# Combine stage: a new split of the low-part work between the Pool and Vector engines, with deeper look-ahead

A Trainium2 kernel in raw Bass, reviewed for correctness before it was run.

## The reference

~~~python
import numpy as np
import jax
import jax.numpy as jnp
def _softmax(x, axis=-1):
    return jax.nn.softmax(x, axis=axis)
def _gelu(x):
    return jax.nn.gelu(x, approximate=True)
def _silu(x):
    return jax.nn.silu(x)
def _sigmoid(x):
    return jax.nn.sigmoid(x)
def _layernorm(x, axis=-1, eps=1e-05):
    m = jnp.mean(x, axis=axis, keepdims=True)
    v = jnp.var(x, axis=axis, keepdims=True)
    return (x - m) / jnp.sqrt(v + eps)
def _scatter_add(tgt, idx, src, axis=0):
    return tgt.at[idx].add(src)
def _segment_sum(src, seg, n):
    return jax.ops.segment_sum(src, seg, n)
kernel_name = 'mk_macaron_d1_jaxref_r4_5ff95c'
def setup_inputs(seed: int=0):
    np.random.seed(seed)
    _w = jnp.asarray
    def _L0_attn_setup():
        import jax, jax.numpy as jnp
        import numpy as np
        CHUNK = 32
        key = jax.random.key(seed)
        ks = jax.random.split(key, 7)
        B, T, D = (4, 2048, 256)
        s = 1.0 / np.sqrt(D)
        return {'x': jax.random.normal(ks[0], (B, T, D), jnp.float32), 'W_q': jax.random.normal(ks[1], (D, D), jnp.float32) * s, 'W_k': jax.random.normal(ks[2], (D, D), jnp.float32) * s, 'W_v': jax.random.normal(ks[3], (D, D), jnp.float32) * s, 'W_g': jax.random.normal(ks[4], (D, D), jnp.float32) * s, 'W_o': jax.random.normal(ks[5], (D, D), jnp.float32) * s, 'log_decay': jax.random.normal(ks[6], (D,), jnp.float32) * 0.1}
    _L0_attn_in = _L0_attn_setup()
    def _L0_ffn_setup():
        import jax, jax.numpy as jnp
        import numpy as np
        B, N, D = (4, 1024, 256)
        E, S, F = (16, 64, 512)
        DO = 256
        EPS = 1e-05
        def _layernorm(x, g, b):
            mu = jnp.mean(x, axis=-1, keepdims=True)
            var = jnp.mean(jnp.square(x - mu), axis=-1, keepdims=True)
            return (x - mu) * jax.lax.rsqrt(var + EPS) * g + b
        key = jax.random.key(seed)
        ks = jax.random.split(key, 8)
        d = {'x': jax.random.normal(ks[0], (B, N, D), dtype=jnp.float32), 'norm_g': jnp.ones((D,), jnp.float32), 'norm_b': jnp.zeros((D,), jnp.float32), 'slot_g': jnp.ones((D,), jnp.float32), 'slot_b': jnp.zeros((D,), jnp.float32), 'scale': jnp.ones((1,), jnp.float32), 'slot_embeds': jax.random.normal(ks[1], (E, S, D), jnp.float32) / np.sqrt(D), 'Wg': jax.random.normal(ks[2], (E, D, F), jnp.float32) * np.sqrt(2.0 / (D + F)), 'bg': jnp.zeros((E, F), jnp.float32), 'Wu': jax.random.normal(ks[3], (E, D, F), jnp.float32) * np.sqrt(2.0 / (D + F)), 'bu': jnp.zeros((E, F), jnp.float32), 'Wd': jax.random.normal(ks[4], (E, F, DO), jnp.float32) * np.sqrt(2.0 / (F + DO)), 'bd': jnp.zeros((E, DO), jnp.float32)}
        return d
    _L0_ffn_in = _L0_ffn_setup()
    _d = {'L0_attn_x': _L0_attn_in['x'], 'L0_attn_W_q': _L0_attn_in['W_q'], 'L0_attn_W_k': _L0_attn_in['W_k'], 'L0_attn_W_v': _L0_attn_in['W_v'], 'L0_attn_W_g': _L0_attn_in['W_g'], 'L0_attn_W_o': _L0_attn_in['W_o'], 'L0_attn_log_decay': _L0_attn_in['log_decay'], 'L0_ffn_norm_g': _L0_ffn_in['norm_g'], 'L0_ffn_norm_b': _L0_ffn_in['norm_b'], 'L0_ffn_slot_g': _L0_ffn_in['slot_g'], 'L0_ffn_slot_b': _L0_ffn_in['slot_b'], 'L0_ffn_scale': _L0_ffn_in['scale'], 'L0_ffn_slot_embeds': _L0_ffn_in['slot_embeds'], 'L0_ffn_Wg': _L0_ffn_in['Wg'], 'L0_ffn_bg': _L0_ffn_in['bg'], 'L0_ffn_Wu': _L0_ffn_in['Wu'], 'L0_ffn_bu': _L0_ffn_in['bu'], 'L0_ffn_Wd': _L0_ffn_in['Wd'], 'L0_ffn_bd': _L0_ffn_in['bd']}
    _x0 = _d['L0_attn_x']
    _d['L0_attn_x'] = jax.random.normal(jax.random.fold_in(jax.random.key(seed), 1), (4, 2048, 256), dtype=_x0.dtype)
    del _x0
    return _d
def reference(L0_attn_x, L0_attn_W_q, L0_attn_W_k, L0_attn_W_v, L0_attn_W_g, L0_attn_W_o, L0_attn_log_decay, L0_ffn_norm_g, L0_ffn_norm_b, L0_ffn_slot_g, L0_ffn_slot_b, L0_ffn_scale, L0_ffn_slot_embeds, L0_ffn_Wg, L0_ffn_bg, L0_ffn_Wu, L0_ffn_bu, L0_ffn_Wd, L0_ffn_bd):
    def _L0_attn_ref(x, W_q, W_k, W_v, W_g, W_o, log_decay):
        import jax, jax.numpy as jnp
        import numpy as np
        CHUNK = 32
        B, T, D = x.shape
        C = CHUNK
        nc = T // C
        Q = x @ W_q.T
        K = x @ W_k.T
        V = x @ W_v.T
        decay = jax.lax.stop_gradient(jax.nn.sigmoid(log_decay[0]))
        pos = jnp.arange(C, dtype=x.dtype)
        diff = pos[:, None] - pos[None, :]
        mask = jnp.where(diff >= 0, decay ** diff, jnp.zeros((), x.dtype))
        Qc = Q.reshape(B, nc, C, D)
        Kc = K.reshape(B, nc, C, D)
        Vc = V.reshape(B, nc, C, D)
        S = jnp.einsum('bncd,bnkd->bnck', Qc, Kc) * mask
        O = jnp.einsum('bnck,bnkd->bncd', S, Vc).reshape(B, T, D)
        gate = jax.nn.sigmoid(x @ W_g.T)
        out = gate * O @ W_o.T + x
        return out
    def _L0_ffn_ref(x, norm_g, norm_b, slot_g, slot_b, scale, slot_embeds, Wg, bg, Wu, bu, Wd, bd):
        import jax, jax.numpy as jnp
        import numpy as np
        B, N, D = (4, 1024, 256)
        E, S, F = (16, 64, 512)
        DO = 256
        EPS = 1e-05
        def _layernorm(x, g, b):
            mu = jnp.mean(x, axis=-1, keepdims=True)
            var = jnp.mean(jnp.square(x - mu), axis=-1, keepdims=True)
            return (x - mu) * jax.lax.rsqrt(var + EPS) * g + b
        x = _layernorm(x, norm_g, norm_b)
        se = _layernorm(slot_embeds, slot_g, slot_b) * scale
        logits = jnp.einsum('bnd,esd->bnes', x, se)
        dispatch = jax.nn.softmax(logits, axis=1)
        combine = jax.nn.softmax(logits.reshape(x.shape[0], x.shape[1], -1), axis=-1)
        slots = jnp.einsum('bnd,bnes->besd', x, dispatch)
        gate = jax.nn.gelu(jnp.einsum('besd,edf->besf', slots, Wg) + bg[None, :, None, :], approximate=False)
        up = jnp.einsum('besd,edf->besf', slots, Wu) + bu[None, :, None, :]
        eout = jnp.einsum('besf,efo->beso', gate * up, Wd) + bd[None, :, None, :]
        eout = eout.reshape(eout.shape[0], -1, eout.shape[-1])
        return jnp.einsum('bns,bso->bno', combine, eout)
    x = L0_attn_x
    x = x + 0.5 * _L0_ffn_ref(_layernorm(x, axis=-1), L0_ffn_norm_g, L0_ffn_norm_b, L0_ffn_slot_g, L0_ffn_slot_b, L0_ffn_scale, L0_ffn_slot_embeds, L0_ffn_Wg, L0_ffn_bg, L0_ffn_Wu, L0_ffn_bu, L0_ffn_Wd, L0_ffn_bd)
    x = x + _L0_attn_ref(_layernorm(x, axis=-1), L0_attn_W_q, L0_attn_W_k, L0_attn_W_v, L0_attn_W_g, L0_attn_W_o, L0_attn_log_decay)
    x = x + 0.5 * _L0_ffn_ref(_layernorm(x, axis=-1), L0_ffn_norm_g, L0_ffn_norm_b, L0_ffn_slot_g, L0_ffn_slot_b, L0_ffn_scale, L0_ffn_slot_embeds, L0_ffn_Wg, L0_ffn_bg, L0_ffn_Wu, L0_ffn_bu, L0_ffn_Wd, L0_ffn_bd)
    return x
_drawn_inputs = setup_inputs
def setup_inputs(seed=0):
    import zlib
    import numpy as np
    out = dict(_drawn_inputs(seed))
    spreads = {'L0_ffn_norm_g': (1.0, 0.2),
     'L0_ffn_norm_b': (0.0, 0.1),
     'L0_ffn_slot_g': (1.0, 0.2),
     'L0_ffn_slot_b': (0.0, 0.1),
     'L0_ffn_bg': (0.0, 0.1),
     'L0_ffn_bu': (0.0, 0.1),
     'L0_ffn_bd': (0.0, 0.1)}
    factors = {}
    for name, (base, spread) in spreads.items():
        noise = np.random.default_rng([zlib.crc32(name.encode()), seed]).standard_normal(out[name].shape)
        drawn = base * np.exp(spread * noise) if base else spread * noise
        out[name] = jnp.asarray(drawn.astype(out[name].dtype))
    for name, factor in factors.items():
        out[name] = (out[name] * factor).astype(out[name].dtype)
    return out
~~~

## The kernel before

This version passed the check below.

Parts that the change does not touch are left out, as marked.

~~~python
from contextlib import ExitStack
import concourse.bass as bass
from concourse import mybir
F32 = mybir.dt.float32
F32R = mybir.dt.float32r
ALU = mybir.AluOpType
ACT = mybir.ActivationFunctionType
AX_X = mybir.AxisListType.X
P = 128
B, T, D = 4, 2048, 256
E, S, F = 16, 64, 512
CHUNK = 32
EPS = 1e-5
KD = D // P
KF = F // P
SL = E * S
NSC = SL // P
GT = 4
GN = GT * P
NG = T // GN
BANK = 512
HB = SL // BANK
DMA = 16
class Scope:
# ... lines 25 to 27 left out
    def sb(self, name, shape, dt=F32):
        return self.ctx.enter_context(self.nc.sbuf_tensor(self.tag + name, shape, dt))
    def ps(self, name, shape):
        return self.ctx.enter_context(self.nc.psum_tensor(self.tag + name, shape, F32))
    def sem(self, name):
        self.sems.append(self.nc.alloc_semaphore(self.tag + name))
# ... lines 34 to 46 left out
def setup_stage(nc, c, prm):
    with ExitStack() as ctx:
# ... lines 49 to 62 left out
        LOADS = 8 + 2 * KD
# ... lines 64 to 152 left out
def route_stage(nc, c, tag, x_in, slots, neg_row_max, logits_dram, xn_dram):
    with ExitStack() as ctx:
# ... lines 155 to 183 left out
        slot_max = al.sem("slot_max")
        exp_done, e_tr, e_hi_done, e_lo_done = (al.sem(n) for n in ("exp_done", "e_tr", "e_hi_done", "e_lo_done"))
        xs_hi_done, xs_done, dispatched = (al.sem(n) for n in ("xs_hi_done", "xs_done", "dispatched"))
        tsum_done, inv_done, diag_done = (al.sem(n) for n in ("tsum_done", "inv_done", "diag_done"))
        inv_mm, inv_out = al.sem("inv_mm"), al.sem("inv_out")
        block = ctx.enter_context(nc.Block())
        LAST = B * NG - 1
        HALF = NSC // 2
# ... lines 192 to 197 left out
        def exp_of(g, fill):
            return et if fill else lt[:, g, :, :]
        def exists(b, g, ahead):
            return not isinstance(b, int) or b * NG + g + ahead <= LAST
        @block.sync
        def _(sp):
# ... lines 204 to 220 left out
            def emit(b, fill, drain):
                for g in range(NG):
# ... lines 223 to 226 left out
                    if fill and not drain and g == NG - 1:
                        sp.wait_ge(xn_stored[0], DMA)
                        sp.dma_start(xback[0][:, :, :], xn_dram[0]).then_inc(xback_loaded[0], DMA)
                    if fill and exists(b, g, 3):
                        sp.wait_ge(xT_tr, KD * (i + 2))
                        sp.wait_ge(xn_stored[par], DMA * ((i + 1) // 2 + 1))
                        load_x(i + 3, par)
                    if fill and exists(b, g, 2):
                        store_xn(i + 2, g % 2)
                    if fill:
# ... lines 237 to 244 left out
        def _(pool):
# ... lines 246 to 260 left out
            def emit(b, fill, drain):
                for g in range(NG):
                    i = b * NG + g
                    if fill and exists(b, g, 2):
                        norm_scale(i + 2, g % 2)
                        normalize(i + 2, g % 2)
            batches(pool, emit)
        @block.vector
        def _(dve):
# ... lines 270 to 299 left out
            def negative_max(b, i, j, h, drain):
                dve.wait_ge(slot_max, HALF * i + 2 * (h + 1))
                if drain:
                    dve.wait_ge(exp_done, NSC * (j + 1))
                half = slice(h * HALF, (h + 1) * HALF)
                dve.tensor_reduce(neg_max[:, half], gmax[:, half, :], AX_X, ALU.max, negate=True).then_inc(max_done, 1)
# ... lines 306 to 331 left out
            def emit(b, fill, drain):
                for g in range(NG):
                    i = b * NG + g
                    j = i - NG
                    def maxima(pair):
                        if fill:
# ... lines 338 to 343 left out
                            if pair == 3:
                                over_chunks_max(g, i, 4)
                                if g < NG - 1:
                                    max_over_tokens(b, g, i, pair)
                    nxt2 = fill and exists(b, g, 2)
                    def tile(t):
                        if drain:
# ... lines 351 to 353 left out
                    if fill and not drain and g > 0:
                        row_max(g - 1, b, i - 1)
                    if fill and exists(b, g, 1):
                        for k in range(KD):
                            transposed_lo(i + 1, (g + 1) % 2, k)
# ... lines 359 to 364 left out
                    if drain and g == NG - 1:
                        dve.wait_ge(exp_done, NSC * (j + 1))
                        dve.tensor_reduce(tsum[:, :], gsum[:, :, :], AX_X, ALU.add).then_inc(tsum_done, 1)
                        dve.wait_ge(tsum_done, 1 + b)
# ... lines 369 to 395 left out
        def _(act):
# ... lines 397 to 399 left out
            def logits_out(b, g, i, sc, drain):
                act.wait_ge(logit_mm, NSC * i + sc + 1)
                if drain:
                    act.wait_ge(exp_done, NSC * (i - NG) + sc + 1)
                    act.wait_ge(lt_stored[g], DMA * b)
                act.activation(lt[:, g, sc, :], ps_l[sc % 2][:, :], ACT.Identity,
                               bias=c["slot_shift"][:, sc:sc + 1]).then_inc(logit_out, 1)
            def exponentials(g, fill, chunks):
                for sc in chunks:
                    act.activation(exp_of(g, fill)[:, sc, :], lt[:, g, sc, :], ACT.Exp, bias=neg_max[:, sc:sc + 1],
                                   accum_out=gsum[:, sc, g:g + 1]).then_inc(exp_done, 1)
            act.sem_inc(inv_out, 1)
            for k in range(KD):
                transposed_hi(0, 0, k)
            def emit(b, fill, drain):
                for g in range(NG):
# ... lines 416 to 424 left out
                    if fill:
                        logits_out(b, g, i, 0, drain)
                        if late:
                            logits_out(b, g, i, 1, drain)
                    if fill and exists(b, g, 1):
                        for k in range(KD):
                            transposed_hi(i + 1, (g + 1) % 2, k)
# ... lines 432 to 459 left out
                    if fill and g == NG - 1:
                        act.wait_ge(tsum_done, 1 + b)
                        act.wait_ge(e_tr, 1 + HB * GT * b * NG)
                        more = exists(b, g, 1)
                        if not more:
                            act.wait_ge(lt_stored[0], DMA * B)
# ... lines 466 to 477 left out
        def _(pe):
# ... lines 479 to 529 left out
            def emit(b, fill, drain):
                for g in range(NG):
# ... lines 532 to 534 left out
                    mm = (lambda sc: logits(i, g % 2, sc, begin)) if fill else (lambda sc: None)
                    nxt = fill and exists(b, g, 1)
                    late = fill and not drain and g > 0
                    mm(0)
                    if late:
                        transpose_row_max(i - 1)
                        mm(1)
                    if nxt:
                        pe.wait_ge(xT_lo_done, KD * (i + 1))
                        if not begin:
# ... lines 545 to 553 left out
                    if drain and (fill or g == 0):
                        pe.wait_ge(exp_done, NSC * (j + 1))
                        if nxt:
                            pe.wait_ge(xT_lo_done, KD * (i + 2))
                        else:
# ... lines 559 to 565 left out
                    for t in range(GT):
                        if drain:
# ... lines 568 to 576 left out
                            elif not fill:
                                pe.wait_ge(exp_done, NSC * (j + 2))
                                transpose_exp(j + 1, g + 1, 0, False)
                            dispatch(b, g, j, t)
                        if t < NSC - 5:
                            mm(5 + t)
                    if fill and (drain or g == NG - 1):
                        if nxt:
                            pe.wait_ge(xT_lo_done, KD * (i + 2))
                        if drain and g == NG - 1:
# ... lines 587 to 589 left out
def expert_stage(nc, c, tag, prm, slots, eout, neg_row_max, max_rows_dram):
    with ExitStack() as ctx:
# ... lines 592 to 599 left out
        R = B * S
# ... lines 601 to 660 left out
                                       ALU.subtract).then_inc(up_lo, 1)
                    if not first:
                        pool.wait_ge(down_mm, e - 1)
                    pool_wait(pool, c, down_loaded[q], DMA * (pair + 1))
                    pool.tensor_scalar(hi["d"][q][:, :, :], raw["d"][q][:, :, :], 1.0, 0.0, ALU.mult, ALU.add).then_inc(down_hi, 1)
                    pool.wait_ge(down_hi, e + 1)
                    pool.tensor_tensor(lo["d"][q][:, :, :], raw["d"][q][:, :, :], rd(hi["d"][q][:, :, :]),
                                       ALU.subtract).then_inc(down_lo, 1)
            pairs(pool, emit)
        @block.scalar
        def _(act):
            def weights_hi(e, pair, q, first):
                act.wait_ge(gate_up_loaded[q], 2 * DMA * (pair + 1))
                if not first:
                    act.wait_ge(hidden_mm, KF * (e - 1))
                for n in "gu":
                    act.activation(hi[n][q][:, :, :], raw[n][q][:, :, :], ACT.Copy).then_inc(gate_up_hi, 1)
                act.activation(in_hi[q][:, :, :].rearrange("p k (b s) -> p k b s", s=S), slots[:, :, e, :, :],
                               ACT.Copy).then_inc(in_hi_done, 1)
            nrm = neg_row_max[:, :, :, :].rearrange("p b g t -> p (b g t)")
            act.activation(max_parts[:, 0, :], nrm, ACT.Copy).then_inc(max_hi_done, 1)
            weights_hi(0, 0, 0, True)
            act.wait_ge(max_tr, 1)
            act.activation(max_rows[:, :], ps_m[:, 0:P], ACT.Copy).then_inc(max_out, 1)
            def emit(pair, first, last):
                for q in range(2):
                    e = 2 * pair + q
                    if not (last and q == 1):
                        weights_hi(e + 1, pair + q, 1 - q, first and q == 0)
                    for f in range(KF):
                        act.wait_ge(hidden_mm, KF * e + f + 1)
                        if f == 0 and not first:
                            act.wait_ge(h_lo_done, e - 1)
                        act.activation(gel[q][:, f, :], ps_h[f][:, 0:R], ACT.Gelu,
                                       bias=c["biases"][:, bass.ds(e * KF + f, 1)]).then_inc(gelu_done, 1)
                    act.wait_ge(hidden_out, KF * (e + 1))
                    if not first:
                        act.wait_ge(down_mm, e - 1)
                    act.activation(h_hi[q][:, :, :], gel[q][:, :, :], ACT.Copy).then_inc(h_hi_done, 1)
            emit(0, True, False)
            with act.Fori(1, E // 2 - 1) as pair:
                emit(pair, False, False)
            emit(E // 2 - 1, False, True)
        @block.vector
        def _(dve):
            def parts_lo(e, q):
                dve.wait_ge(gate_up_hi, 2 * e + 1)
                dve.tensor_tensor(lo["g"][q][:, :, :], raw["g"][q][:, :, :], rd(hi["g"][q][:, :, :]),
                                  ALU.subtract).then_inc(gate_lo, 1)
                dve.wait_ge(in_hi_done, e + 1)
                for k in range(KD):
                    last = dve.tensor_tensor(in_lo[q][:, k, :].rearrange("p (b s) -> p b s", s=S), slots[:, k, e, :, :],
                                             rd(in_hi[q][:, k, :]).rearrange("p (b s) -> p b s", s=S), ALU.subtract)
                last.then_inc(in_lo_done, 1)
            def rows_out(e, pair, q):
                dve.wait_ge(down_mm, e + 1)
                dve.wait_ge(bd_loaded[q], DMA * (pair + 1))
                for b in range(B):
                    half = slice((b % 2) * S, (b % 2) * S + S)
                    dve.tensor_tensor(eout[q * S:(q + 1) * S, b, pair, :], ps_o[q][half, (b // 2) * D:(b // 2 + 1) * D],
                                      bd[q][half, :], ALU.add).then_inc(eout_done, 1)
            dve.sem_inc(eout_done, 1)
            dve.wait_ge(max_hi_done, 1)
            dve.tensor_tensor(max_parts[:, 1, :], neg_row_max[:, :, :, :].rearrange("p b g t -> p (b g t)"),
                              rd(max_parts[:, 0, :]), ALU.subtract).then_inc(max_lo_done, 1)
            parts_lo(0, 0)
            def emit(pair, first, last):
                for q in range(2):
                    e = 2 * pair + q
                    if not (last and q == 1):
                        parts_lo(e + 1, 1 - q)
                    for f in range(KF):
                        dve.wait_ge(gelu_done, KF * e + f + 1)
                        dve.scalar_tensor_tensor(out=gel[q][:, f, :], in0=ps_h[f][:, R:2 * R],
                                                 scalar=c["biases"][:, bass.ds(E * KF + e * KF + f, 1)],
                                                 in1=gel[q][:, f, :], op0=ALU.add, op1=ALU.mult).then_inc(hidden_out, 1)
                    dve.wait_ge(h_hi_done, e + 1)
                    dve.tensor_tensor(h_lo[q][:, :, :], gel[q][:, :, :], rd(h_hi[q][:, :, :]), ALU.subtract).then_inc(h_lo_done, 1)
                    if not (first and q == 0):
                        rows_out(e - 1, pair - 1 + q, 1 - q)
            emit(0, True, False)
            with dve.Fori(1, E // 2 - 1) as pair:
                emit(pair, False, False)
            emit(E // 2 - 1, False, True)
            rows_out(E - 1, E // 2 - 1, 1)
        @block.tensor
        def _(pe):
            def hidden(e, q, first):
                pe.wait_ge(gate_lo, e + 1)
                pe.wait_ge(up_lo, e + 1)
                pe.wait_ge(in_lo_done, e + 1)
                for f in range(KF):
                    if not (first and q == 0):
                        pe.wait_ge(hidden_out, KF * (e - 1) + f + 1)
                    cols = slice(f * P, (f + 1) * P)
                    for i, n in enumerate("gu"):
                        out = ps_h[f][:, i * R:(i + 1) * R]
                        for k in range(KD):
                            pe.matmul(out, hi[n][q][:, k, cols], in_hi[q][:, k, :], start=k == 0, stop=False)
                            pe.matmul(out, hi[n][q][:, k, cols], in_lo[q][:, k, :], start=False, stop=False)
                            mm = pe.matmul(out, lo[n][q][:, k, cols], in_hi[q][:, k, :], start=False, stop=k == KD - 1)
                    mm.then_inc(hidden_mm, 1)
            def down(e, q, first):
                pe.wait_ge(h_lo_done, e + 1)
                pe.wait_ge(down_lo, e + 1)
                if not first:
                    pe.wait_ge(eout_done, 1 + B * (e - 1))
                for r in range(R // P):
                    out, rows = ps_o[q][:, r * D:(r + 1) * D], slice(r * P, (r + 1) * P)
                    for f in range(KF):
                        pe.matmul(out, h_hi[q][:, f, rows], hi["d"][q][:, f, :], start=f == 0, stop=False)
                        pe.matmul(out, h_hi[q][:, f, rows], lo["d"][q][:, f, :], start=False, stop=False)
                        mm = pe.matmul(out, h_lo[q][:, f, rows], hi["d"][q][:, f, :], start=False, stop=f == KF - 1)
                mm.then_inc(down_mm, 1)
            pe.wait_ge(max_hi_done, 1)
            pe.wait_ge(max_lo_done, 1)
            pe.transpose(ps_m[:, 0:P], rd(max_parts[:, :, :]).rearrange("p h n -> p (h n)"), c["ident"][:, :]).then_inc(max_tr, 1)
            hidden(0, 0, True)
            hidden(1, 1, True)
            down(0, 0, True)
            with pe.Fori(1, E // 2) as pair:
                hidden(2 * pair, 0, False)
                down(2 * pair - 1, 1, False)
                hidden(2 * pair + 1, 1, False)
                down(2 * pair, 0, False)
            down(E - 1, 1, False)
def combine_stage(nc, c, tag, x_in, x_out, logits_dram, max_rows_dram, eout):
    NT = T // P
    W = 2 * D + 2
    LO = D + 2
    BY_POOL = (1, 3, 5, 7)
    BY_DVE = tuple(sc for sc in range(NSC) if sc not in BY_POOL)
    TAIL = 5
    AHEAD = 6
    with ExitStack() as ctx:
        al = Scope(nc, ctx, tag)
        lt = [al.sb(f"lt{i}", [P, NSC, GN]) for i in range(2)]
        e_hi, e_lo = al.sb("e_hi", [P, NSC, GN], F32R), al.sb("e_lo", [P, NSC, GN], F32R)
        xin = [al.sb(f"xin{i}", [P, GT, D]) for i in range(2)]
        xout = [al.sb(f"xout{i}", [P, GT, D]) for i in range(2)]
        eo = al.sb("eo", [P, 2, NSC, W], F32R)
        max_rows = [al.sb(f"max_rows{i}", [P, GN], F32R) for i in range(2)]
        ones = al.sb("ones", [P, P], F32R)
        half_inv = [al.sb(f"half_inv{t}", [P, 1]) for t in range(GT)]
        ps_r = [al.ps(f"ps_r{i}", [P, BANK]) for i in range(2)]
        ps_e = [al.ps(f"ps_e{i}", [P, BANK]) for i in range(2)]
        ps_y = [al.ps(f"ps_y{t}", [P, BANK]) for t in range(GT)]
        lt_loaded = [[al.sem(f"lt_loaded{i}{h}") for h in range(2)] for i in range(2)]
        rows_loaded = [al.sem(f"rows_loaded{i}") for i in range(2)]
        x_loaded = [al.sem(f"x_loaded{i}") for i in range(2)]
        stored = [al.sem(f"stored{i}") for i in range(2)]
        names = ("zeroed", "max_mm", "shifted", "exp_done", "hi_done", "lo_by_dve", "lo_by_pool",
                 "inv_done", "chunk_used", "mixed", "finished", "twos_done", "eo_hi_done", "eo_lo_done")
        (zeroed, max_mm, shifted, exp_done, hi_done, lo_by_dve, lo_by_pool,
         inv_done, chunk_used, mixed, finished, twos_done, eo_hi_done, eo_lo_done) = (al.sem(n) for n in names)
        block = ctx.enter_context(nc.Block())
        LAST = B * NG - 1
        def batches(eng, emit):
            emit(0)
            with eng.Fori(1, B - 1) as b:
                emit(b)
            emit(B - 1)
        def exists(b, g, ahead):
            return not isinstance(b, int) or b * NG + g + ahead <= LAST
        def known(b, g):
            return b * NG + g if isinstance(b, int) else B * NG
        @block.sync
        def _(sp):
            x_g = x_in.rearrange("b (g p t) d -> (b g) p t d", g=NG, t=GT)
            y_g = x_out.rearrange("b (g p t) d -> (b g) p t d", g=NG, t=GT)
            def load_logits(n, par, h):
                half = slice(h * NSC // 2, (h + 1) * NSC // 2)
                sp.dma_start(lt[par][:, half, :], logits_dram[n][:, half, :]).then_inc(lt_loaded[par][h], DMA)
            def load_max_rows(n, par):
                sp.dma_start(rd(max_rows[par][0:2, :]), max_rows_dram[:, n, :]).then_inc(rows_loaded[par], DMA)
            def load_x(n, par):
                sp.dma_start(xin[par][:, :, :], x_g[n]).then_inc(x_loaded[par], DMA)
            def store(n, par):
                sp.wait_ge(finished, GT * (n + 1))
                sp.dma_start(y_g[n], xout[par][:, :, :]).then_inc(stored[par], DMA)
            load_logits(0, 0, 0)
            sp.wait_ge(zeroed, 2)
            load_max_rows(0, 0)
            load_logits(0, 0, 1)
            load_max_rows(1, 1)
            load_x(0, 0)
            load_logits(1, 1, 0)
            load_logits(1, 1, 1)
            load_x(1, 1)
            def emit(b):
                for g in range(NG):
                    i = b * NG + g
                    if known(b, g) >= 1:
                        store(i - 1, (g + 1) % 2)
                        if exists(b, g, 1):
                            load_x(i + 1, (g + 1) % 2)
                    if exists(b, g, 2):
                        sp.wait_ge(max_mm, i + 1)
                        load_max_rows(i + 2, g % 2)
                        for h in range(2):
                            sp.wait_ge(lo_by_pool, len(BY_POOL) * i + (h + 1) * len(BY_POOL) // 2)
                            load_logits(i + 2, g % 2, h)
            batches(sp, emit)
            store(LAST, 1)
            for s in stored:
                sp.wait_ge(s, B * NG // 2 * DMA)
        @block.gpsimd
        def _(pool):
            def lo_part(n, par, sc):
                pool.wait_ge(hi_done, NSC * n + sc + 1)
                pool.tensor_tensor(e_lo[:, sc, :], lt[par][:, sc, :], rd(e_hi[:, sc, :]),
                                   ALU.subtract).then_inc(lo_by_pool, 1)
            def slot_out_lo(b, par, sc):
                pool.wait_ge(eo_hi_done, NSC * b + sc + 1)
                pool.tensor_tensor(eo[:, par, sc, LO:W], eout[:, b, sc, :], rd(eo[:, par, sc, 0:D]),
                                   ALU.subtract).then_inc(eo_lo_done, 1)
            for par in range(2):
                pool.memset(rd(max_rows[par][:, :]), 0.0).then_inc(zeroed, 1)
            pool.memset(rd(ones[:, :]), 1.0).then_inc(twos_done, 1)
            pool.memset(rd(eo[:, :, :, D:LO]), 2.0).then_inc(twos_done, 1)
            def emit(b):
                for g in range(NG):
                    i = b * NG + g
                    for m, sc in enumerate(BY_POOL):
                        lo_part(i, g % 2, sc)
                        if exists(b, 0, NG) and m < NSC // NG:
                            slot_out_lo(b + 1, (b + 1) % 2, NSC // NG * g + m)
            batches(pool, emit)
        @block.vector
        def _(dve):
            def shift(n, par, sc):
                if sc == 0:
                    dve.wait_ge(max_mm, n + 1)
                if sc % (NSC // 2) == 0:
                    dve.wait_ge(lt_loaded[par][sc // (NSC // 2)], DMA * (n // 2 + 1))
                dve.tensor_tensor(lt[par][:, sc, :], lt[par][:, sc, :], ps_r[par][:, :], ALU.add).then_inc(shifted, 1)
            def lo_part(n, par, sc):
                dve.wait_ge(hi_done, NSC * n + sc + 1)
                dve.tensor_tensor(e_lo[:, sc, :], ps_e[BY_DVE.index(sc) % 2][:, :], rd(e_hi[:, sc, :]),
                                  ALU.subtract).then_inc(lo_by_dve, 1)
            def finish(n, par, t, first):
                dve.wait_ge(mixed, GT * n + t + 1)
                dve.reciprocal(half_inv[t][:, :], ps_y[t][:, D:D + 1]).then_inc(inv_done, 1)
                if t == 0:
                    dve.wait_ge(x_loaded[par], DMA * (n // 2 + 1))
                    if not first:
                        dve.wait_ge(stored[par], DMA * (n // 2))
                dve.wait_ge(inv_done, GT * n + t + 1)
                dve.scalar_tensor_tensor(out=xout[par][:, t, :], in0=ps_y[t][:, 0:D], scalar=half_inv[t][:, :],
                                         in1=xin[par][:, t, :], op0=ALU.mult, op1=ALU.add).then_inc(finished, 1)
            for sc in range(AHEAD):
                shift(0, 0, sc)
            for sc in range(NSC):
                dve.wait_ge(eo_hi_done, sc + 1)
                dve.tensor_tensor(eo[:, 0, sc, LO:W], eout[:, 0, sc, :], rd(eo[:, 0, sc, 0:D]), ALU.subtract)\
                   .then_inc(eo_lo_done, 1)
            lo_part(0, 0, 0)
            def emit(b):
                for g in range(NG):
                    i = b * NG + g
                    n = known(b, g)
                    for sc in range(NSC):
                        nxt = (sc + AHEAD) // NSC
                        if exists(b, g, nxt):
                            shift(i + nxt, (g + nxt) % 2, (sc + AHEAD) % NSC)
                        nxt = (sc + 2) // NSC
                        if exists(b, g, nxt) and (sc + 2) % NSC in BY_DVE:
                            lo_part(i + nxt, (g + nxt) % 2, (sc + 2) % NSC)
                        if sc >= NSC - 2:
                            for t in range(1) if sc == NSC - 2 else range(1, GT):
                                finish(i, g % 2, t, n < 2)
            batches(dve, emit)
        @block.scalar
        def _(act):
            def slot_out_hi(b, par, sc):
                act.activation(eo[:, par, sc, 0:D], eout[:, b, sc, :], ACT.Copy).then_inc(eo_hi_done, 1)
            def exponential(n, par, sc, first):
                act.wait_ge(shifted, NSC * n + sc + 1)
                if sc in BY_DVE:
                    k = BY_DVE.index(sc)
                    if not (first and k < 2):
                        act.wait_ge(lo_by_dve, len(BY_DVE) * n + k - 1)
                    act.activation(ps_e[k % 2][:, :], lt[par][:, sc, :], ACT.Exp).then_inc(exp_done, 1)
                else:
                    act.activation(lt[par][:, sc, :], lt[par][:, sc, :], ACT.Exp).then_inc(exp_done, 1)
            def hi_part(n, par, sc, first):
                act.wait_ge(exp_done, NSC * n + sc + 1)
                if not first:
                    if sc < TAIL:
                        act.wait_ge(chunk_used, TAIL * (n - 1) + sc + 1)
                    else:
                        act.wait_ge(mixed, GT * n)
                src = ps_e[BY_DVE.index(sc) % 2][:, :] if sc in BY_DVE else lt[par][:, sc, :]
                act.activation(e_hi[:, sc, :], src, ACT.Copy).then_inc(hi_done, 1)
            for sc in range(NSC):
                slot_out_hi(0, 0, sc)
            exponential(0, 0, 0, True)
            def emit(b):
                for g in range(NG):
                    i = b * NG + g
                    for sc in range(NSC):
                        nxt = (sc + 1) // NSC
                        if exists(b, g, nxt):
                            exponential(i + nxt, (g + nxt) % 2, (sc + 1) % NSC, known(b, g) + nxt == 0)
                        hi_part(i, g % 2, sc, known(b, g) == 0)
                        if exists(b, 0, NG) and sc % (NSC // 2) == NSC // 2 - 1:
                            if g == 0 and sc < NSC // 2 and known(b, g) > 0:
                                act.wait_ge(mixed, NT * b)
                            slot_out_hi(b + 1, (b + 1) % 2, NSC // NG * g + sc // (NSC // 2))
            batches(act, emit)
        @block.tensor
        def _(pe):
            def spread_max(n, par, first):
                pe.wait_ge(rows_loaded[par], DMA * (n // 2 + 1))
                if not first:
                    pe.wait_ge(shifted, NSC * (n - 1))
                pe.matmul(ps_r[par][:, :], ones[:, :], max_rows[par][:, :], start=True, stop=True).then_inc(max_mm, 1)
            def by_hi(n, bpar, t, sc):
                tile = slice(t * P, (t + 1) * P)
                pe.matmul(ps_y[t][:, 0:LO], e_hi[:, sc, tile], eo[:, bpar, sc, 0:LO], start=sc == 0, stop=False)
                return pe.matmul(ps_y[t][:, 0:D], e_hi[:, sc, tile], eo[:, bpar, sc, LO:W], start=False, stop=False)
            def by_lo(n, bpar, t, sc):
                tile = slice(t * P, (t + 1) * P)
                return pe.matmul(ps_y[t][:, 0:LO], e_lo[:, sc, tile], eo[:, bpar, sc, 0:LO], start=False, stop=sc == NSC - 1)
            def lo_ready(n, sc):
                if sc in BY_POOL:
                    pe.wait_ge(lo_by_pool, len(BY_POOL) * n + BY_POOL.index(sc) + 1)
                else:
                    pe.wait_ge(lo_by_dve, len(BY_DVE) * n + BY_DVE.index(sc) + 1)
            pe.wait_ge(twos_done, 2)
            spread_max(0, 0, True)
            spread_max(1, 1, True)
            def emit(b):
                for g in range(NG):
                    i = b * NG + g
                    bpar = b % 2
                    if g == 0:
                        pe.wait_ge(eo_lo_done, NSC * (b + 1))
                    for sc in range(TAIL + 1):
                        pe.wait_ge(hi_done, NSC * i + sc + 1)
                        for t in range(GT):
                            if sc == 0 and known(b, g) > 0:
                                pe.wait_ge(finished, GT * (i - 1) + t + 1)
                            by_hi(i, bpar, t, sc)
                        if sc >= 1:
                            lo_ready(i, sc - 1)
                            for t in range(GT):
                                mm = by_lo(i, bpar, t, sc - 1)
                            mm.then_inc(chunk_used, 1)
                    if exists(b, g, 2):
                        spread_max(i + 2, g % 2, False)
                    for t in range(GT):
                        for sc in range(TAIL + 1, NSC):
                            if t == 0:
                                pe.wait_ge(hi_done, NSC * i + sc + 1)
                            by_hi(i, bpar, t, sc)
                        for sc in range(TAIL, NSC):
                            if t == 0:
                                lo_ready(i, sc)
                            mm = by_lo(i, bpar, t, sc)
                        mm.then_inc(mixed, 1)
            batches(pe, emit)
def attention_stage(nc, c, tag, prm, x_in, x_out):
    NGR = B * NG
    with ExitStack() as ctx:
        al = Scope(nc, ctx, tag)
        w_raw = {n: al.sb(f"w_{n}", [P, KD, D]) for n in "qkvgo"}
        w_hi = {n: al.sb(f"hi_{n}", [P, KD, D], F32R) for n in "mvgo"}
        w_lo = {n: al.sb(f"lo_{n}", [P, KD, D], F32R) for n in "mvgo"}
        ld, zcol = al.sb("ld", [P, 1]), al.sb("zcol", [P, 6])
        steps, mask = al.sb("steps", [P, P]), al.sb("mask", [P, P])
        xin = [al.sb(f"xin{i}", [P, GT, D]) for i in range(2)]
        xn = [al.sb(f"xn{i}", [P, GT, D]) for i in range(2)]
        base = [al.sb(f"base{i}", [P, GT, D]) for i in range(2)]
        xout = [al.sb(f"xout{i}", [P, GT, D]) for i in range(2)]
        xT_hi = [al.sb(f"xT_hi{i}", [P, KD, GN], F32R) for i in range(2)]
        xT_lo = [al.sb(f"xT_lo{i}", [P, KD, GN], F32R) for i in range(2)]
        xT = [al.sb(f"xT{i}", [P, KD, GN]) for i in range(2)]
        qT, v = al.sb("qT", [P, KD, GN]), al.sb("v", [P, GT, D])
        gate = [al.sb(f"gate{i}", [P, KD, GN]) for i in range(2)]
        sc = al.sb("sc", [P, GT, P])
        o, o_hi, o_lo = al.sb("o", [P, KD, GN]), al.sb("o_hi", [P, KD, GN], F32R), al.sb("o_lo", [P, KD, GN], F32R)
        stats, mv = al.sb("stats", [P, GT, 6]), [al.sb(f"mv{i}", [P, GT, 2]) for i in range(2)]
        var_eps, rstd = al.sb("var_eps", [P, GT]), [al.sb(f"rstd{i}", [P, GT]) for i in range(2)]
        ps = [al.ps(f"ps{i}", [P, BANK]) for i in range(8)]
        ps_t, ps_q, ps_v, ps_g = ps[0:2], ps[2:4], ps[4:6], ps[6:8]
        def weights_block():
            with ExitStack() as wctx:
                wa = Scope(nc, wctx, tag + "w_")
                loaded, w_tr, hi_done, lo_done = (wa.sem(n) for n in ("loaded", "w_tr", "hi_done", "lo_done"))
                z_step, a_step, steps_done, mask_done = (wa.sem(n) for n in ("z_step", "a_step", "steps_done", "mask_done"))
                block = wctx.enter_context(nc.Block())
                jobs = [(n, k) for n in "mvgo" for k in range(KD)]
                @block.sync
                def _(sp):
                    for n in "qkvgo":
                        sp.dma_start(w_raw[n][:, :, :], prm["W_" + n].rearrange("(k p) d -> p k d", p=P)).then_inc(loaded, DMA)
                    sp.dma_start(ld[:, :], prm["log_decay"][0:1].rearrange("(a n) -> a n", a=1).to_broadcast([P, 1]))                      .then_inc(loaded, DMA)
# ... lines 1059 to 1334 left out
def feed_forward(nc, c, tag, prm, x_in, x_out, scratch):
    with ExitStack() as ctx:
        neg_row_max = ctx.enter_context(nc.sbuf_tensor(tag + "neg_row_max", [P, B, NG, GT], F32))
        with nc.sbuf_tensor(tag + "slots", [P, KD, E, B, S], F32) as slots:
            route_stage(nc, c, tag + "r_", x_in, slots, neg_row_max, scratch["logits"], scratch["normalized"])
            eout = ctx.enter_context(nc.sbuf_tensor(tag + "eout", [P, B, NSC, D], F32, side="right"))
            expert_stage(nc, c, tag + "e_", prm, slots, eout, neg_row_max, scratch["max_rows"])
        combine_stage(nc, c, tag + "c_", x_in, x_out, scratch["logits"], scratch["max_rows"], eout)
def macaron_kernel(nc, prm, out):
    with ExitStack() as ctx:
# ... lines 1345 to 1349 left out
        scratch = {"logits": nc.dram_tensor("logits", (B * NG, P, NSC, GN), F32, kind="Internal").ap(),
                   "max_rows": nc.dram_tensor("max_rows", (2, B * NG, GN), F32, kind="Internal").ap(),
                   "normalized": nc.dram_tensor("normalized", (B * NG, P, GT, D), F32, kind="Internal").ap()}
        x_a = nc.dram_tensor("x_after_ffn", (B, T, D), F32, kind="Internal").ap()
        x_b = nc.dram_tensor("x_after_attention", (B, T, D), F32, kind="Internal").ap()
# ... lines 1355 to 1358 left out
_INS = {"x": "L0_attn_x", "W_q": "L0_attn_W_q", "W_k": "L0_attn_W_k", "W_v": "L0_attn_W_v", "W_g": "L0_attn_W_g",
# ... lines 1360 to 1363 left out
def kernel(**inputs):
# ... lines 1365 to 1370 left out
    for short, name in _INS.items():
        a = _np.ascontiguousarray(inputs[name])
        arrays[f"in_{name}"] = a
        prm[short] = nc.dram_tensor(f"in_{name}", a.shape, _mybir.dt.from_np(a.dtype), kind="ExternalInput").ap()
    out = nc.dram_tensor("out", (B, T, D), _mybir.dt.float32, kind="ExternalOutput").ap()
# ... lines 1376 to 1379 left out
~~~

## The change

The change rebalances the software pipeline of `combine_stage`. The Pool engine now takes the low parts of the even slot chunks and VectorE those of the odd ones. VectorE adds the row maxima a whole group ahead (`AHEAD = 8`) and forms its low parts four chunks ahead (`LO_AHEAD = 4`). `TAIL` drops to 4 so that PE releases the first four chunks one by one, and the logit reload gains a wait on `exp_done` because the last chunk of each half is now an odd one, read only through PSUM.

~~~diff
--- before.py
+++ after.py
@@ -787,12 +787,13 @@
 def combine_stage(nc, c, tag, x_in, x_out, logits_dram, max_rows_dram, eout):
     NT = T // P
     W = 2 * D + 2
     LO = D + 2
-    BY_POOL = (1, 3, 5, 7)
+    BY_POOL = (0, 2, 4, 6)
     BY_DVE = tuple(sc for sc in range(NSC) if sc not in BY_POOL)
-    TAIL = 5
-    AHEAD = 6
+    TAIL = 4
+    AHEAD = 8
+    LO_AHEAD = 4
     with ExitStack() as ctx:
         al = Scope(nc, ctx, tag)
         lt = [al.sb(f"lt{i}", [P, NSC, GN]) for i in range(2)]
         e_hi, e_lo = al.sb("e_hi", [P, NSC, GN], F32R), al.sb("e_lo", [P, NSC, GN], F32R)
@@ -858,8 +859,9 @@
                         sp.wait_ge(max_mm, i + 1)
                         load_max_rows(i + 2, g % 2)
                         for h in range(2):
                             sp.wait_ge(lo_by_pool, len(BY_POOL) * i + (h + 1) * len(BY_POOL) // 2)
+                            sp.wait_ge(exp_done, NSC * i + (h + 1) * NSC // 2)
                             load_logits(i + 2, g % 2, h)
             batches(sp, emit)
             store(LAST, 1)
             for s in stored:
@@ -913,20 +915,22 @@
             for sc in range(NSC):
                 dve.wait_ge(eo_hi_done, sc + 1)
                 dve.tensor_tensor(eo[:, 0, sc, LO:W], eout[:, 0, sc, :], rd(eo[:, 0, sc, 0:D]), ALU.subtract)\
                    .then_inc(eo_lo_done, 1)
-            lo_part(0, 0, 0)
+            for sc in range(LO_AHEAD):
+                if sc in BY_DVE:
+                    lo_part(0, 0, sc)
             def emit(b):
                 for g in range(NG):
                     i = b * NG + g
                     n = known(b, g)
                     for sc in range(NSC):
                         nxt = (sc + AHEAD) // NSC
                         if exists(b, g, nxt):
                             shift(i + nxt, (g + nxt) % 2, (sc + AHEAD) % NSC)
-                        nxt = (sc + 2) // NSC
-                        if exists(b, g, nxt) and (sc + 2) % NSC in BY_DVE:
-                            lo_part(i + nxt, (g + nxt) % 2, (sc + 2) % NSC)
+                        nxt = (sc + LO_AHEAD) // NSC
+                        if exists(b, g, nxt) and (sc + LO_AHEAD) % NSC in BY_DVE:
+                            lo_part(i + nxt, (g + nxt) % 2, (sc + LO_AHEAD) % NSC)
                         if sc >= NSC - 2:
                             for t in range(1) if sc == NSC - 2 else range(1, GT):
                                 finish(i, g % 2, t, n < 2)
             batches(dve, emit)
~~~

## The check

The check is the build for the chip, then a run in the instruction-level simulator with its race detector on. The run must end, and the outputs must be finite and agree with the reference within bounds. The ways it can end:

A. it passes
B. a data race: two accesses to the same memory (SBUF, PSUM or DRAM) that nothing orders, a PSUM bank conflict among them
C. a semaphore race: a wait that different increments can meet, or an increment or clear that is not ordered with a wait and can change what the wait sees
D. deadlock or hang: instructions wait on each other for ever, whether the build finds the cycle, the simulator stops, or the run times out
E. NaN or inf turns up in an output or on the way
F. wrong values: finite, but they differ from the reference by more than the check allows
G. a read of memory that was never written or still holds another tile's data, or an access out of bounds
H. the build refuses the kernel: no space, an operand or instruction that the hardware rules do not allow, or a check of the builder such as low-precision accumulation
I. the chip stops the program with an error

## The review, before the run

Sizes: NSC=8, NG=4, GT=4, 16 groups. BY_POOL=(0,2,4,6), so BY_DVE=(1,3,5,7).

**Logit tiles `lt`.** Half h is reloaded after `lo_by_pool` reaches 4i+2(h+1) and `exp_done` reaches 8i+4(h+1). For h=0 that covers Pool chunks 0 and 2 and the exponentials of chunks 1 and 3. For h=1 it covers the rest. The two waits are sufficient.

**`ps_e`.** `act.wait_ge(lo_by_dve, len(BY_DVE) * n + k - 1)` waits for the low part two uses earlier. Four uses per group keep the parity. VectorE makes 2 + 16·4 − 2 = 64 low parts, in order 1,3,5,7. Safe.

**`e_hi`, `e_lo`.** PE raises `chunk_used` four times per group, matching `TAIL * (n - 1) + sc + 1`. Chunks 4 to 7 wait for `mixed` ≥ 4n. PE runs `by_hi` 0–4 then 5–7, and `by_lo` 0–3 then 4–7. Every chunk appears once, and `stop` falls on the last. Safe.

**`ps_r`.** `spread_max(i+2)` waits for `shifted` ≥ 8(i+1), which covers all shifts of group i. Shifts total 8 + 15·8 = 128. Safe.

**Deadlock.** VectorE's group i runs shift(i+1,0..7), with lo(i,5) at sc=1, lo(i,7) at 3, lo(i+1,1) at 5, finish 0 at 6, then lo(i+1,3) and finishes 1–3 at 7.
- lo(i+1,3) needs `chunk_used` ≥ 4i+4, which PE reaches without any finish of group i.
- exp(i,7) needs lo(i,3), issued in the previous group.
- Pool's second `slot_out_lo` waits for ACT at sc=7, which needs only shift(i+1,0) and `mixed` of group i−1.
- The loads for i+1 depend only on group i−1.

No cycle found.

**`eo_lo_done`: least trusted.** Two engines increment this semaphore. VectorE adds 8 in its prologue for batch 0, and Pool adds 8 for each later batch. PE waits `pe.wait_ge(eo_lo_done, NSC * (b + 1))`, which is 8 at b=0. The count means "batch 0 ready" only if Pool's first increment comes after all eight from VectorE.

Pool's first `slot_out_lo(1, 1, 0)` waits for `eo_hi_done` ≥ 9. ACT raises that after `hi_part(0,3)` at sc=3 of group 0.
- Before the change, ACT had just issued exp(0,4). Chunk 4 was BY_DVE index 2, so it waited for `lo_by_dve` ≥ 1. That was VectorE's `lo_part(0,0,0)`, placed after the eight `eo` subtractions. Pool's increment was therefore ordered behind them.
- Now chunk 4 belongs to Pool, and exp(0,4) waits only for `shifted` ≥ 5. Chunks 1 and 3 are indices 0 and 1, skipped by `if not (first and k < 2)`. `known(b, g) > 0` is false at b=0, so the `mixed` wait is absent too. Nothing on the path from ACT to Pool follows VectorE's `eo` loop.

The first exponential waiting on `lo_by_dve` is now exp(0,5), after `slot_out_hi(1,1,0)`. One Pool increment is thus unordered against VectorE's eight, and PE's wait for 8 can be met by 7+1.

Timing makes this plausible. `AHEAD = 8` puts eight 512-column shifts ahead of the `eo` loop. ACT needs only about nine 512-column operations before releasing Pool.

The data itself seems safe. The only piece that can be missing is `eo[:, 0, 7, LO:W]`. PE reads it after `hi_done` ≥ 8, which follows exp(0,7) and `lo_by_dve` ≥ 2, hence the `eo` loop. Values should stay right, but the wait is ambiguous and a detector of semaphore ordering should object.

**Other checks.** `stored`, `x_loaded`, `rows_loaded` and `max_mm` keep their counts. Shapes, dtypes and the eight PSUM banks are unchanged. The arithmetic is the same, so numerics hold.

Chances: A 17%, B 8%, C 66%, D 4%, E 0.5%, F 1.5%, G 1%, H 1.5%, I 0.5%.

Forecast: C

## The result

The version failed with a semaphore race.

~~~text
SemaphoreRace: PE (I-8389) waits for semaphore $123 f1c_eo_lo_done >= 8, which can be met by DVE (I-7000) (incremented it to 1), DVE (I-7002) (incremented it to 2), DVE (I-7004) (incremented it to 3), DVE (I-7006) (incremented it to 4), DVE (I-7008) (incremented it to 5), DVE (I-7010) (incremented it to 6), DVE (I-7012) (incremented it to 7), DVE (I-7014) (incremented it to 8) and also by DVE (I-7000) (incremented it to 1), DVE (I-7002) (incremented it to 2), DVE (I-7004) (incremented it to 3), DVE (I-7006) (incremented it to 4), DVE (I-7008) (incremented it to 5), DVE (I-7010) (incremented it to 6), DVE (I-7012) (incremented it to 7), Pool (I-6640) (incremented it to 9): on hardware the wait may pass after either.
~~~

## The repair

A later version passed the same check. Against the failing version:

~~~diff
--- before.py
+++ after.py
@@ -805,21 +805,23 @@
         half_inv = [al.sb(f"half_inv{t}", [P, 1]) for t in range(GT)]
         ps_r = [al.ps(f"ps_r{i}", [P, BANK]) for i in range(2)]
         ps_e = [al.ps(f"ps_e{i}", [P, BANK]) for i in range(2)]
         ps_y = [al.ps(f"ps_y{t}", [P, BANK]) for t in range(GT)]
         lt_loaded = [[al.sem(f"lt_loaded{i}{h}") for h in range(2)] for i in range(2)]
         rows_loaded = [al.sem(f"rows_loaded{i}") for i in range(2)]
         x_loaded = [al.sem(f"x_loaded{i}") for i in range(2)]
         stored = [al.sem(f"stored{i}") for i in range(2)]
         names = ("zeroed", "max_mm", "shifted", "exp_done", "hi_done", "lo_by_dve", "lo_by_pool",
-                 "inv_done", "chunk_used", "mixed", "finished", "twos_done", "eo_hi_done", "eo_lo_done")
+                 "inv_done", "chunk_used", "mixed", "finished", "twos_done", "eo_hi_done", "eo_lo_first",
+                 "eo_lo_done", "half_read")
         (zeroed, max_mm, shifted, exp_done, hi_done, lo_by_dve, lo_by_pool,
-         inv_done, chunk_used, mixed, finished, twos_done, eo_hi_done, eo_lo_done) = (al.sem(n) for n in names)
+         inv_done, chunk_used, mixed, finished, twos_done, eo_hi_done, eo_lo_first,
+         eo_lo_done, half_read) = (al.sem(n) for n in names)
         block = ctx.enter_context(nc.Block())
         LAST = B * NG - 1
         def batches(eng, emit):
             emit(0)
             with eng.Fori(1, B - 1) as b:
                 emit(b)
             emit(B - 1)
         def exists(b, g, ahead):
             return not isinstance(b, int) or b * NG + g + ahead <= LAST
@@ -854,18 +856,19 @@
                     if known(b, g) >= 1:
                         store(i - 1, (g + 1) % 2)
                         if exists(b, g, 1):
                             load_x(i + 1, (g + 1) % 2)
                     if exists(b, g, 2):
                         sp.wait_ge(max_mm, i + 1)
                         load_max_rows(i + 2, g % 2)
                         for h in range(2):
                             sp.wait_ge(lo_by_pool, len(BY_POOL) * i + (h + 1) * len(BY_POOL) // 2)
+                            sp.sem_inc(half_read, 1)
                             sp.wait_ge(exp_done, NSC * i + (h + 1) * NSC // 2)
                             load_logits(i + 2, g % 2, h)
             batches(sp, emit)
             store(LAST, 1)
             for s in stored:
                 sp.wait_ge(s, B * NG // 2 * DMA)
         @block.gpsimd
         def _(pool):
             def lo_part(n, par, sc):
@@ -909,19 +912,19 @@
                         dve.wait_ge(stored[par], DMA * (n // 2))
                 dve.wait_ge(inv_done, GT * n + t + 1)
                 dve.scalar_tensor_tensor(out=xout[par][:, t, :], in0=ps_y[t][:, 0:D], scalar=half_inv[t][:, :],
                                          in1=xin[par][:, t, :], op0=ALU.mult, op1=ALU.add).then_inc(finished, 1)
             for sc in range(AHEAD):
                 shift(0, 0, sc)
             for sc in range(NSC):
                 dve.wait_ge(eo_hi_done, sc + 1)
                 dve.tensor_tensor(eo[:, 0, sc, LO:W], eout[:, 0, sc, :], rd(eo[:, 0, sc, 0:D]), ALU.subtract)\
-                   .then_inc(eo_lo_done, 1)
+                   .then_inc(eo_lo_first, 1)
             for sc in range(LO_AHEAD):
                 if sc in BY_DVE:
                     lo_part(0, 0, sc)
             def emit(b):
                 for g in range(NG):
                     i = b * NG + g
                     n = known(b, g)
                     for sc in range(NSC):
                         nxt = (sc + AHEAD) // NSC
@@ -992,20 +995,22 @@
                 else:
                     pe.wait_ge(lo_by_dve, len(BY_DVE) * n + BY_DVE.index(sc) + 1)
             pe.wait_ge(twos_done, 2)
             spread_max(0, 0, True)
             spread_max(1, 1, True)
             def emit(b):
                 for g in range(NG):
                     i = b * NG + g
                     bpar = b % 2
-                    if g == 0:
-                        pe.wait_ge(eo_lo_done, NSC * (b + 1))
+                    if g == 0 and known(b, g) == 0:
+                        pe.wait_ge(eo_lo_first, NSC)
+                    elif g == 0:
+                        pe.wait_ge(eo_lo_done, NSC * b)
                     for sc in range(TAIL + 1):
                         pe.wait_ge(hi_done, NSC * i + sc + 1)
                         for t in range(GT):
                             if sc == 0 and known(b, g) > 0:
                                 pe.wait_ge(finished, GT * (i - 1) + t + 1)
                             by_hi(i, bpar, t, sc)
                         if sc >= 1:
                             lo_ready(i, sc - 1)
                             for t in range(GT):
~~~

## Which parts matter

Each of these was run through the same check:

- only the part of the repair at lines 814 to 816 (from `"inv_done", "chunk_used", "mixed", "finished", "twos_done", "eo_hi_don`) of the failing version: failed with a semaphore race, as before
- the repair without its part at lines 863 to 863 (from `sp.wait_ge(exp_done, NSC * i + (h + 1) * NSC // 2)`) of the failing version: passed the check
- the repair without its part at lines 918 to 918 (from `.then_inc(eo_lo_done, 1)`) of the failing version: deadlocked ("DeadlockException: Deadlock detected! / simulate(): machine quiescent with 22 timeline(s) still parked — deadlock: /   core 0 I-6385: parked on SemWait { wait: SyncWait { sync_type: semaphore, id: 120, ant_name: Some("f1c_finished"), wait_mode: sem_ge_imm, wait_value: Some(4), wait_reg: None }, receive_overhead_ns: 0 }")
- the repair without its part at lines 1001 to 1002 (from `if g == 0:`) of the failing version: deadlocked ("DeadlockException: Deadlock detected! / simulate(): machine quiescent with 22 timeline(s) still parked — deadlock: /   core 0 I-6385: parked on SemWait { wait: SyncWait { sync_type: semaphore, id: 120, ant_name: Some("f1c_finished"), wait_mode: sem_ge_imm, wait_value: Some(4), wait_reg: None }, receive_overhead_ns: 0 }")

## Why

The message names two increment sets for PE's first `eo_lo_done` wait: eight from VectorE, or seven from VectorE and one from Pool. The wait is `pe.wait_ge(eo_lo_done, NSC * (b + 1))`, which asks for 8 at b=0.

Two engines raised that semaphore. VectorE's prologue raised it once per chunk of batch 0, and Pool's `slot_out_lo` raised it for each later batch. A count of 8 means "batch 0 is ready" only if every Pool increment comes after all eight from VectorE.

Before the change, a side path kept that order:
- Pool's first `slot_out_lo(1, 1, 0)` needs `eo_hi_done` ≥ 9.
- ACT gives the ninth increment at sc=3 of group 0, after it has issued exp(0,4).
- Chunk 4 had index 2 in BY_DVE = (0,2,4,6). Its exponential therefore waited for `lo_by_dve` ≥ 4·0 + 2 − 1 = 1.
- The first `lo_by_dve` increment came from `lo_part(0, 0, 0)`, which stands after VectorE's loop over `eo`.

With `BY_POOL = (0, 2, 4, 6)`, chunk 4 belongs to Pool, and exp(0,4) waits only for `shifted` ≥ 5. Chunks 1 and 3 have k = 0 and 1, which `if not (first and k < 2)` exempts. The first `lo_by_dve` wait moves to exp(0,5), issued one step after ACT's ninth `eo_hi_done`. Nothing then places Pool's first increment behind VectorE's loop.

The next Pool piece needs `eo_hi_done` ≥ 10. ACT raises that at sc=7, after exp(0,5) and its wait. So exactly one Pool increment floats, as the message shows. In the simulated run that increment was the ninth; the detector objects because nothing orders it.

By the code, the rise of `AHEAD` from 6 to 8 is not the cause: shift(0,0,4) precedes the `eo` loop under both values. That separation was not run.

The repair gives batch 0 its own semaphore, `eo_lo_first`, raised only by VectorE, and PE's first wait asks for `NSC` of it. `eo_lo_done` is then raised by Pool alone, and PE waits for `NSC * b`. Each of these two semaphores now has one in-order producer, so a count identifies the increments behind it. This cures the ambiguity; it does not silence the check.

The part runs agree:
- The names alone (lines 814 to 816) still race, as before.
- Without the increment change at line 918, nothing raises `eo_lo_first`, so PE's first wait never ends. The run deadlocked.
- Without the wait change at lines 1001 to 1002, PE waits for 8 on a semaphore that only Pool raises. Pool can add two in group 0. Its first low part of group 1 needs `hi_done` ≥ 9, for which ACT needs `chunk_used`, and PE raises that only after its wait. The run deadlocked.
- Both deadlock texts name a waiter on `f1c_finished` ≥ 4. That is downstream: `finish` needs `mixed`, which PE raises after the stalled wait.
- Without `sp.sem_inc(half_read, 1)`, the repair passed. `half_read` has no part in the cure, and no line shown waits on it.

No run isolated `BY_POOL`, `LO_AHEAD` or `TAIL`. The message does not say whether any wrong data could be read.

## On a chip

The wait could pass on a chip with seven VectorE pieces done and one from Pool, but the code shows no wrong value following from it. Only `eo[:, 0, 7, LO:W]` could still be missing, and PE reads it after `hi_done` ≥ 8, which follows exp(0,7), its wait for `lo_by_dve` ≥ 2 and so the whole `eo` loop. This rests on the code; nothing was run on a chip.

## The review in hindsight

The review forecast C and named the semaphore, both engines and the count 7+1, as in the message. The deciding step was to ask what ordered Pool's first increment behind VectorE's eight before the change. It then found that chunk 4 had left BY_DVE: "exp(0,4) waits only for `shifted` ≥ 5". It also checked the exemption for k < 2 and the absent `mixed` wait, which closed two other ways by which the order could have held; it did not mention that `hi_part` skips its `chunk_used` and `mixed` waits in group 0.

One supporting remark was weak. "Timing makes this plausible" counted ACT's operations up to the release of Pool but not Pool's own work before its increment. In the run the Pool increment was the ninth, so the early arrival did not happen there. The forecast did not need it, because the missing order alone makes the race.

## What to carry to other kernels

When one semaphore is raised by two engines and its count is read as "this batch is ready", write down the chain of waits that puts one engine's increments behind the other's. That chain may run through a buffer-reuse wait on an unrelated semaphore, so recheck it whenever work is reassigned between engines or indices shift, with the first-trip exemptions in force. With a single producer, check instead that its increments fire in order, each at the completion of its own work; the Trainium skill's "DMA: Bandwidth & Descriptors" gives the like warning for two DMAs in flight on one semaphore. When splitting a semaphore, move the increment and the wait together: either one alone deadlocked here.
